# A change to a kernel

A Trainium2 kernel in raw Bass. Each change is traced through the code before it is run; then its result is given, and at the end why.

## The inputs

The reference program's inputs, by name, type and shape:

~~~text
x: float32 [8192, 128]
adj: float32 [8192, 8192]
L0_gnn_W: float32 [128, 128]
L0_ffn_gate_w: float32 [128, 8]
L0_ffn_gate_b: float32 [8]
L0_ffn_W1: float32 [8, 128, 256]
L0_ffn_b1: float32 [8, 256]
L0_ffn_W2: float32 [8, 256, 128]
L0_ffn_b2: float32 [8, 128]
L1_gnn_weight: float32 [256, 128]
L1_gnn_bias: float32 [128]
L1_ffn_Wg: float32 [128, 8]
L1_ffn_bg: float32 [8]
L1_ffn_W1: float32 [8, 128, 256]
L1_ffn_b1: float32 [8, 256]
L1_ffn_W2: float32 [8, 256, 128]
L1_ffn_b2: float32 [8, 128]
~~~

## The kernel

This version passes the check below. Parts that the changes do not touch are left out, as marked.

~~~python
from contextlib import ExitStack
import numpy as np
import concourse.bass as bass
from concourse import mybir
F32 = mybir.dt.float32
F32R = mybir.dt.float32r
ALU = mybir.AluOpType
ACT = mybir.ActivationFunctionType
AX = mybir.AxisListType
P = 128
N = 8192
D = 128
E = 8
H = 256
TOPK = 2
PW = 1024
NP = N // PW
JB = N // P
TT = PW // P
CH = 512
CT = CH // P
NC = PW // CH
RING = 4
WIDE = 2 * RING
WT = 2 * E * H // PW
UNITS = NC * E
LEAD = 3
LN_EPS = 1e-5
ROW_TILES = NP * TT * 8
def schedule(kind, tiles=JB, lead=0):
    at = {}
    def put(pos, *what):
        at.setdefault(pos, []).append(what)
    def front(s, c):
        put(s - 1, "own_sum", 1, c)
        put(s + 2, "own_turn", 1, c)
        put(s + 4, "graph_out", 1, c)
        put(s + 6, "moments", 1, c)
        put(s + 8, "normalise", 1, c)
        put(s + 10, "turn", 1, c)
        put(s + 12, "gate", 1, c)
        put(s + 14, "softmax", 1, c)
        put(s + 16, "choose", 1, c)
        put(s + 18, "weights_turn", 1, c)
    def units(s, spacing, back, c):
        for e in range(E):
            put(s + spacing * e, "unit", back, c, e)
            put(s + spacing * (e + 1), "second", back, c, e)
# ... lines 49 to 84 left out
        for k in range(tiles):
            if slots[k] == pos:
                yield ("tile", JB - tiles + k)
        if pos < JB - 1:
            yield from at.get(pos - (lead if tiles else 0), ())
        elif pos == JB - 1:
            for late in range(pos - (lead if tiles else 0), JB):
                yield from at.get(late, ())
def ahead(tiles):
    return LEAD * JB // max(tiles, 1) if tiles else 0
ORDER = ("unit", "second", "save", "add")
CLOSE = RING - 1
AFTER = {CLOSE: (("close", 0), ("saved", 0)), 7: (("degrees", 0), ("next1", 0)), 15: (("next2", 0),),
         17: (("next_hi", 0),), 23: (("next3", 0), ("next1", 1)), 31: (("next2", 1),), 33: (("next_hi", 1),),
         39: (("next3", 1), ("low_out", 0)), 43: (("low_out", 1),), 47: (("low_add", 0),), 51: (("low_add", 1),)}
def row_pass(p):
    rows = [[("row", t, c) for c in range(p, NP)] for t in range(TT)]
    cols = [[("col", jb) for jb in range(t * p, (t + 1) * p)] for t in range(TT)]
    if p == 1:
        return sum(rows, []) + sum(cols, [])
    return sum((r + c for r, c in zip(rows, cols)), [])
def index(G, jb):
    if isinstance(G, int) and G < NP:
        return LOW + sum(JB - q * TT for q in range(G)) + jb - G * TT
    return G * JB + jb
LOW = sum(p * TT for p in range(NP))
class Steps:
    def __init__(self, eng, sem):
        self.eng, self.sem, self.done, self.shift = eng, sem, 0, None
    def loop(self, var, first, per, times):
        self.shift, self.start, self.per, self.times = (var - first) * per, self.done, per, times
    def end_loop(self):
        assert self.done == self.start + self.per, (self.done - self.start, self.per)
        self.done, self.shift = self.start + self.per * self.times, None
    def wait(self, ins):
        ins.then_inc(self.sem, 1)
        self.done += 1
        self.eng.wait_ge(self.sem, self.done if self.shift is None else self.shift + self.done)
def two_layers(nc, x, adj_rows, adj_cols, w_gnn0, w_gnn1_own, w_gnn1_agg, bias_gnn1, w_experts,
               b1, b2, w_gate, b_gate, ident_in, select_in, below_in, out):
    ctx = ExitStack()
    with ctx:
        def sb(name, shape, dt=F32):
            return ctx.enter_context(nc.sbuf_tensor(name, shape, dt))
        def sem(name):
            return ctx.enter_context(nc.semaphore(name))
# ... lines 131 to 134 left out
        a_hi = sb("a_hi", [P, RING, PW], F32R)
        a_lo = sb("a_lo", [P, RING, PW], F32R)
        with nc.sbuf_tensor("early", [P, WIDE - RING, PW], F32) as early:
            pass
        w_hi = sb("w_hi", [P, WT, PW], F32R)
        w_lo = sb("w_lo", [P, WT, PW], F32R)
        xn = sb("xn", [P, TT, D])
        xt_hi = sb("xt_hi", [P, NC, CH], F32R)
        xt_lo = sb("xt_lo", [P, NC, CH], F32R)
# ... lines 144 to 156 left out
        ident = sb("ident", [P, P])
# ... lines 158 to 164 left out
        ones = sb("ones", [P, 1], F32R)
# ... lines 166 to 170 left out
        deg = sb("deg", [P, TT])
# ... lines 172 to 188 left out
        acc = ctx.enter_context(nc.psum_tensor("acc", [P, NC, CH], F32))
        hid = ctx.enter_context(nc.psum_tensor("hid", [P, 2, CH], F32))
        cwb = ctx.enter_context(nc.psum_tensor("cwb", [P, CH], F32))
        yps = ctx.enter_context(nc.psum_tensor("yps", [P, CH], F32))
        mix = ctx.enter_context(nc.psum_tensor("mix", [P, NC, CH], F32))
        consts_in = sem("consts_in")
        x_in = sem("x_in")
        landed = [sem(f"landed{i}") for i in range(WIDE)]
        consts_hi = sem("consts_hi")
        consts_lo = sem("consts_lo")
        row_sum_act = sem("row_sum_act")
        row_sum_dve = sem("row_sum_dve")
        w_hi_made = sem("w_hi_made")
        w_lo_made = sem("w_lo_made")
        a_hi_made = sem("a_hi_made")
        a_lo_made = sem("a_lo_made")
        a_used = sem("a_used")
        y_made = sem("y_made")
        y_hi_made = sem("y_hi_made")
        y_lo_made = sem("y_lo_made")
        acc_saved = sem("acc_saved")
        xn_made = sem("xn_made")
        xt_psum = sem("xt_psum")
        xt_hi_made = sem("xt_hi_made")
        xt_lo_made = sem("xt_lo_made")
# ... lines 214 to 237 left out
        deg_made = sem("deg_made")
        deg_rooted = sem("deg_rooted")
# ... lines 240 to 248 left out
        LATER = NP - 1
        def turns(G, layer, again, c):
            return G * NC + c if layer == 0 else NC * NP + (G - NP) * 2 * NC + 2 * c + again
        def tile_use(G, jb):
            before = ROW_TILES * RING // WIDE + WT - LOW
            return (before + index(G, jb)) // RING if isinstance(G, int) \
                else G * (JB // RING) + (before + jb) // RING
        def panel(t, G, layer, n=TT, first=0):
            if isinstance(G, int):
                a = (G - layer * NP) * TT + first
                return t[:, a:a + n]
            return t[:, bass.ds((G - layer * NP) * TT + first, n)]
        passes = [row_pass(p) for p in range(NP)]
        summed = {}
        for p in range(NP):
            for what, *n in passes[p]:
                if what == "row":
                    k = len(summed)
                    summed[(p, *n)] = (k % 2 == 0, k // 2 + 1)
        def wait_freed(eng, p, item):
            what, *n = item
            if what == "col":
                eng.wait_ge(a_lo_made, index_low(p, n[0]) + 1)
            else:
                by_act, count = summed[(p, *n)]
                eng.wait_ge(row_sum_act if by_act else row_sum_dve, count)
        def wide(k):
            s = k % WIDE
            return raw[:, s] if s < RING else early[:, s - RING]
        def index_low(p, jb):
            return sum(q * TT for q in range(p)) + jb
        block = ctx.enter_context(nc.Block())
        @block.sync
        def _(sp):
            sp.dma_start(xs[:], x).then_inc(x_in, 16)
            for t, src in consts:
                sp.dma_start(t[:], src).then_inc(consts_in, 16)
            for p in range(NP):
                for k, (what, *n) in enumerate(passes[p]):
# ... lines 288 to 290 left out
                    src = adj_rows[p * TT + n[0], n[1]] if what == "row" else adj_cols[p, n[0]]
                    sp.dma_start(wide(k), src).then_inc(landed[k % WIDE], 16)
            def weight_tiles(layer):
                for i in range(WT):
                    if layer == 0:
                        wait_freed(sp, NP - 1, passes[NP - 1][i - WIDE])
                    else:
                        sp.wait_ge(a_lo_made, (NP + 1) * JB - RING + i + 1)
                    sp.dma_start(raw[:, i], w_experts[layer, i]).then_inc(landed[i], 16)
            def col_tiles(G, layer, skip=0):
                for jb in range((G * TT if layer == 0 else 0), JB):
                    if jb >= skip:
                        sp.wait_ge(a_lo_made, index(G, jb) - RING + 1)
                    src = adj_cols[G - layer * NP, jb] if isinstance(G, int) else \
                        adj_cols[bass.ds(G - layer * NP, 1), jb].rearrange("o p n -> (o p) n")
                    sp.dma_start(raw[:, jb % RING], src).then_inc(landed[jb % RING], 16)
            weight_tiles(0)
            sp.wait_ge(w_lo_made, WT)
# ... lines 309 to 323 left out
        def _(pe):
            def three(o, l_hi, l_lo, r_hi, r_lo, start, stop):
                pe.matmul(o, l_hi, r_hi, start=start, stop=False)
                pe.matmul(o, l_hi, r_lo, start=False, stop=False)
                return pe.matmul(o, l_lo, r_hi, start=False, stop=stop)
            def product(jb, first, last):
                s = jb % RING
                for hi_or_lo, left in ((a_hi, y_hi), (a_lo, y_hi), (a_hi, y_lo)):
                    for c in range(NC):
                        mm = pe.matmul(acc[:, c], left[:, jb], hi_or_lo[:, s, c * CH:(c + 1) * CH],
                                       start=(first and hi_or_lo is a_hi and left is y_hi),
                                       stop=(last and left is y_lo))
                mm.then_inc(a_used, 1)
            def low_tile(p, jb):
                if jb == 0 and p > 1:
                    pe.wait_ge(acc_saved, p - 1)
                    pe.wait_ge(deg_made, p)
                if jb % CT == 0:
                    pe.wait_ge(y_lo_made, jb // CT + 1)
                pe.wait_ge(a_lo_made, index_low(p, jb) + 1)
                for part in (a_hi, a_lo):
                    for c in range(NC):
                        pe.matmul(hid[:, c], ones[:].broadcast_to([P, P]), part[:, jb % RING, c * CH:(c + 1) * CH],
                                  start=(jb == 0 and part is a_hi), stop=(jb == p * TT - 1 and part is a_lo))
                product(jb, jb == 0, jb == p * TT - 1)
            def tile(G, layer, jb, first_panel):
                first = jb == (G * TT if layer == 0 else 0)
                if first:
                    pe.wait_ge(acc_saved, G + LATER)
                if first_panel and jb % CT == 0:
                    pe.wait_ge(y_lo_made, layer * NP * NC + jb // CT + 1)
                pe.wait_ge(a_lo_made, index(G, jb) + 1)
                product(jb, first, jb == JB - 1)
            def low_out(n, c):
                pe.wait_ge(acc_saved, n + 1)
                if n > 0:
                    pe.wait_ge(low_added, (n - 1) * NC + c + 1)
                for t in range(CT):
                    mm = pe.matmul(mix[:, c, t * P:(t + 1) * P], acc_s[:, c, t * P:(t + 1) * P], wg0[:],
                                   start=True, stop=True)
                mm.then_inc(graph_psum, 1)
            def bank_free(G, c):
                if isinstance(G, int) and G == 0:
                    pe.wait_ge(low_added, (LATER - 1) * NC + c + 1)
                else:
                    pe.wait_ge(out_added, (G - 1) * NC + c + 1)
            def turn_chunk(G, layer, again, c):
                if layer == 1 and not again:
                    bank_free(G, c)
                pe.wait_ge(xn_made, turns(G, layer, again, c) + 1)
                for t in range(CT):
                    mm = pe.transpose(mix[:, c, t * P:(t + 1) * P], xn[:, c * CT + t], ident[:])
                mm.then_inc(xt_psum, 1)
            def graph_out(G, layer, c):
                pe.wait_ge(acc_saved, G + 1 + LATER)
                if layer == 0:
                    bank_free(G, c)
                if layer == 1:
                    pe.wait_ge(xt_lo_made, turns(G, 1, 0, c) + 1)
                for t in range(CT):
                    o = mix[:, c, t * P:(t + 1) * P]
                    col = slice(t * P, (t + 1) * P)
                    if layer == 1:
                        pe.matmul(o, xt_hi[:, c, col], wg1_own_hi[:], start=True, stop=False)
                        pe.matmul(o, xt_hi[:, c, col], wg1_own_lo[:], start=False, stop=False)
                        pe.matmul(o, xt_lo[:, c, col], wg1_own_hi[:], start=False, stop=False)
                    mm = pe.matmul(o, acc_s[:, c, col], (wg1_agg if layer else wg0)[:],
                                   start=(layer == 0), stop=True)
                mm.then_inc(graph_psum, 1)
            def gates(G, layer, c):
                pe.wait_ge(xt_lo_made, turns(G, layer, layer, c) + 1)
                ge = slice(layer * E, (layer + 1) * E)
                for t in range(CT):
                    col = slice(t * P, (t + 1) * P)
                    mm = three(mix[:, c, t * E:(t + 1) * E], xt_hi[:, c, col], xt_lo[:, c, col],
                               gate_hi[:, ge], gate_lo[:, ge], True, True)
                mm.then_inc(gate_psum, 1)
            def weights_turn(G, c):
                pe.wait_ge(cw_made, G * NC + c + 1)
                for t in range(CT):
                    mm = pe.transpose(mix[0:2 * E, c, t * P:(t + 1) * P], cw_pair[:, t].bitcast(F32), ident[:])
                mm.then_inc(cwt_psum, 1)
            def unit(G, layer, c, e):
                u = G * UNITS + c * E + e
# ... lines 408 to 420 left out
            def second(G, layer, c, e):
# ... lines 422 to 426 left out
                for half in range(2):
# ... lines 428 to 435 left out
                    pe.matmul(yps[:], l_hi, g_lo[:, half], start=False,
                              stop=(e == E - 1 and half == 1)).then_inc(y_done, 1)
            def add(G, c):
                pe.wait_ge(y_saved, G * NC + c + 1)
                for t in range(CT):
                    mm = pe.transpose(mix[:, c, t * P:(t + 1) * P], turn[:, t], ident[:])
                mm.then_inc(out_psum, 1)
            def run(G, kind, layer, e_layer, tiles=JB, first_panel=False):
                for what, *n in schedule(kind, tiles):
                    if what == "tile":
                        tile(G, layer, n[0], first_panel)
                        continue
                    back, c, *e = n
                    if what == "low_out":
                        low_out(LATER - 1, c)
                    if what == "own_turn" and e_layer == 1:
                        turn_chunk(G - back, 1, 0, c)
                    elif what == "graph_out":
                        graph_out(G - back, e_layer, c)
                    elif what == "turn":
                        turn_chunk(G - back, e_layer, e_layer, c)
                    elif what == "gate":
                        gates(G - back, e_layer, c)
                    elif what == "weights_turn":
                        weights_turn(G - back, c)
                    elif what == "unit":
                        unit(G - back, e_layer, c, *e)
                    elif what == "second":
                        second(G - back, e_layer, c, *e)
                    elif what == "add":
                        add(G - back, c)
            pe.wait_ge(consts_lo, 1)
            for p in range(NP):
                for k, (what, *n) in enumerate(passes[p]):
                    if what == "col":
                        low_tile(p, n[0])
                    for stage, c in AFTER.get(k, ()) if p > 1 else ():
                        if stage == "low_out":
                            low_out(p - 2, c)
            run(0, "first", 0, 0, first_panel=True)
            run(1, "second", 0, 0, JB - TT)
            for G in range(2, NP):
                run(G, "steady", 0, 0, JB - G * TT)
            run(NP, "finish", 1, 0, first_panel=True)
            pe.wait_ge(w_lo_made, 2 * WT)
            run(NP + 1, "second", 1, 1)
            with pe.Fori(NP + 2, 2 * NP) as G:
                run(G, "steady", 1, 1)
            run(2 * NP, "finish", 1, 1, tiles=0)
        @block.scalar
        def _(sc):
            def copy(o, i):
                return nc.scalar.activation(o, i, ACT.Copy)
            sc.wait_ge(consts_in, 16 * len(consts))
            copy(select_r[:], select[:])
            for full, hi, _ in splits:
                ins = copy(hi[:], full[:])
            ins.then_inc(consts_hi, 1)
            def next_y(count, p, layer, half):
                sc.wait_ge(y_made, count + 1)
                if isinstance(p, int) and p == NP and half == 0:
                    sc.wait_ge(a_used, NP * JB)
                copy(panel(y_hi, p, layer, CT, half * CT), turn[:]).then_inc(y_hi_made, 1)
            def save_low(n):
                sc.wait_ge(a_used, sum(q * TT for q in range(n + 2)))
                if n > 0:
                    sc.wait_ge(graph_psum, n * NC)
                copy(acc_s[:], acc[:]).then_inc(acc_saved, 1)
            def high(full, s, use, at, used):
                sc.wait_ge(landed[s], (use + 1) * 16)
                if used is not None:
                    sc.wait_ge(a_used, used)
                copy(a_hi[:, at], full).then_inc(a_hi_made, 1)
            for p in range(NP):
                for k, (what, *n) in enumerate(passes[p]):
                    s, use = k % WIDE, (p * JB + k) // WIDE
                    if what == "col":
                        i = index_low(p, n[0])
                        high(wide(k), s, use, i % RING, i - RING + 1 if i >= RING else None)
                    elif summed[(p, *n)][0]:
                        if n[0] == 0 and p > 1:
                            sc.wait_ge(deg_made, p - 1)
                        sc.wait_ge(landed[s], (use + 1) * 16)
                        nc.scalar.activation(wide(k), wide(k), ACT.Copy,
                                             accum_out=sums[:, p % 2, n[0], n[1]:n[1] + 1]).then_inc(row_sum_act, 1)
                    for stage, half in AFTER.get(k, ()):
                        if stage == "saved" and p > 1:
                            save_low(p - 2)
                        elif stage == "next_hi" and p > 0:
                            next_y((p - 1) * NC + half, p - 1, 0, half)
            def weights(layer):
                for i in range(WT):
                    n = ROW_TILES // WIDE if layer == 0 else tile_use(NP + 1, 0)
                    if layer == 0 and i == 0:
                        sc.wait_ge(a_lo_made, LOW)
                        sc.wait_ge(row_sum_dve, len(summed) // 2)
                    sc.wait_ge(landed[i], (n + 1) * 16)
                    copy(w_hi[:, i], raw[:, i]).then_inc(w_hi_made, 1)
            def tile(G, jb, shift):
                high(raw[:, jb % RING], jb % RING, tile_use(G, jb) + shift, jb % RING, index(G, jb) - RING + 1)
            def turned(G, layer, again, c):
                sc.wait_ge(xt_psum, turns(G, layer, again, c) + 1)
                copy(xt_hi[:, c], mix[:, c]).then_inc(xt_hi_made, 1)
            def unit(G, layer, c, e):
                start = isinstance(G, int) and G == 0 and c + e == 0
                for half in range(2):
                    v = (G * UNITS + c * E + e) * 2 + half
                    sc.wait_ge(hid_psum, v + 1)
                    if not start:
                        sc.wait_ge(g_lo_made, v - 1)
                    b = (layer, e * 2 + half)
                    nc.scalar.activation(act[:, half], hid[:, half], ACT.Gelu,
                                         bias=eb1[:, b[0], b[1]:b[1] + 1]).then_inc(gelu_made, 1)
                for half in range(2):
                    v = (G * UNITS + c * E + e) * 2 + half
                    sc.wait_ge(scaled, v + 1)
                    if not start:
                        sc.wait_ge(y_done, v - 1)
                    copy(g_hi[:, half], act[:, half]).then_inc(g_hi_made, 1)
            def save(G, c, nexts):
                sc.wait_ge(y_done, (G * UNITS + (c + 1) * E) * 2)
                if nexts is not None:
                    sc.wait_ge(y_lo_made, nexts)
                if not (isinstance(G, int) and G == 0 and c == 0):
                    sc.wait_ge(out_psum, G * NC + c)
                copy(turn[:].rearrange("p t d -> p (t d)"), yps[:]).then_inc(y_saved, 1)
            def run(G, kind, layer, e_layer, tiles=JB, shift=0):
                nexts = NP * NC if kind == "finish" and tiles else None
                for what, *n in schedule(kind, tiles, ahead(tiles)):
                    if what == "tile":
                        tile(G, n[0], shift)
                        continue
                    back, c, *e = n
                    if what == "acc":
                        sc.wait_ge(a_used, index(G - 1, JB - 1) + 1)
                        if isinstance(G, int) and G == 1:
                            sc.wait_ge(graph_psum, LATER * NC)
                        copy(acc_s[:], acc[:]).then_inc(acc_saved, 1)
                    elif what == "own_turn" and e_layer == 1:
                        turned(G - back, 1, 0, c)
                    elif what == "turn":
                        turned(G - back, e_layer, e_layer, c)
                    elif what == "gate" and e_layer == 0:
                        q = (G - back) * NC + c
                        sc.wait_ge(logits_made, q + 1)
                        nc.scalar.activation(pr[:], lg[:], ACT.Exp).then_inc(exp_made, 1)
                    elif what == "weights_turn":
                        q = (G - back) * NC + c
                        sc.wait_ge(cwt_psum, q + 1)
                        copy(cw_t[:, c], mix[0:2 * E, c]).then_inc(cwt_made, 1)
                    elif what == "unit":
                        unit(G - back, e_layer, c, *e)
                    elif what == "save":
                        save(G - back, c, nexts)
                    elif what == "next2" and kind == "finish":
                        next_y(nexts, back + NP, 1, c)
                        nexts += 1
                    elif what == "next_hi":
                        next_y((NP - 1) * NC + c, NP - 1, 0, c)
                    elif what == "saved":
                        save_low(LATER - 1)
            weights(0)
            run(0, "first", 0, 0)
            run(1, "second", 0, 0, JB - TT)
            for G in range(2, NP):
                run(G, "steady", 0, 0, JB - G * TT)
            run(NP, "finish", 1, 0)
            weights(1)
            run(NP + 1, "second", 1, 1, shift=WT // RING)
            with sc.Fori(NP + 2, 2 * NP) as G:
                run(G, "steady", 1, 1, shift=WT // RING)
            run(2 * NP, "finish", 1, 1, tiles=0)
        @block.gpsimd
        def _(pool):
            def root(t, n, made, done, count):
                pool.wait_ge(made, count + 1)
                nc.gpsimd.tensor_tensor(t[:, 0:n], t[:, 0:n], minus_half[:, 0:n], ALU.pow).then_inc(done, 1)
            def rows_of(p):
                root(deg, TT, deg_made, deg_rooted, p)
                for half in range(NC):
                    root(n_rstd, CT, next_var, next_rstd, p * NC + half)
            def rank_of(q):
                pool.wait_ge(compared, q + 1)
                eq = cmp_eq[:].rearrange("p t a b -> p t (a b)")
                nc.gpsimd.tensor_tensor(eq, eq, below[:].unsqueeze(1).broadcast_to([P, CT, E * E]),
                                        ALU.mult).then_inc(pool_step, 1)
                pool.wait_ge(pool_step, q + 1)
                nc.gpsimd.tensor_tensor(cmp_gt[:], cmp_gt[:], cmp_eq[:], ALU.add).then_inc(rank_made, 1)
            def unit(G, c, e):
                for half in range(2):
                    pool.wait_ge(g_hi_made, (G * UNITS + c * E + e) * 2 + half + 1)
                    nc.gpsimd.tensor_tensor(g_lo[:, half], act[:, half], g_hi[:, half].bitcast(F32),
                                            ALU.subtract).then_inc(g_lo_made, 1)
            def next_low(i):
                pool.wait_ge(y_hi_made, NP * NC + i + 1)
                y = slice(i * CT, (i + 1) * CT)
                nc.gpsimd.tensor_tensor(y_lo[:, y], turn[:], y_hi[:, y].bitcast(F32),
                                        ALU.subtract).then_inc(y_lo_made, 1)
            def run(G, kind, tiles=JB):
                for what, *n in schedule(kind, tiles, ahead(tiles)):
                    if what == "tile":
                        continue
                    back, c, *e = n
                    if what == "moments":
                        root(rstd, CT, token_var, token_rstd, (G - back) * NC + c)
                    elif what == "softmax":
                        rank_of((G - back) * NC + c)
                    elif what == "unit":
                        unit(G - back, c, *e)
                    elif what == "next3" and kind == "finish":
                        next_low(back * NC + c)
                    elif what == "next1" and kind == "finish":
                        root(n_rstd, CT, next_var, next_rstd, NP * NC + back * NC + c)
            nc.gpsimd.memset(minus_half[:], -0.5).then_inc(half_set, 1)
            pool.wait_ge(half_set, 1)
            with pool.Fori(0, NP) as p:
                rows_of(p)
            run(1, "second", JB - TT)
            for G in range(2, NP):
                run(G, "steady", JB - G * TT)
            run(NP, "finish")
            run(NP + 1, "second")
            with pool.Fori(NP + 2, 2 * NP) as G:
                run(G, "steady")
            run(2 * NP, "finish", tiles=0)
        @block.vector
        def _(ve):
            v = nc.vector
            steps = Steps(ve, dve_step)
            steps.wait(v.memset(ones[:].bitcast(F32), 1.0))
            ve.wait_ge(consts_hi, 1)
            for full, hi, lo in splits:
                ins = v.tensor_tensor(lo[:], full[:], hi[:].bitcast(F32), ALU.subtract)
            ins.then_inc(consts_lo, 1)
            ve.wait_ge(x_in, 16)
            def moments(p, layer, first, n, st, m, r, var_sem):
                v.memset(pad[:], 0.0)
                for t in range(n):
                    ins = v.bn_stats(st[:, t], panel(xs, p, layer, 1, first + t).rearrange("p o d -> p (o d)"))
                steps.wait(ins)
                v.memset(pad[:], 0.0)
                for t in range(n):
                    ins = v.bn_aggr(m[:, t], st[:, t])
                steps.wait(ins)
                v.tensor_scalar(r[:, 0:n], m[:, 0:n, 1], LN_EPS, None, ALU.add).then_inc(var_sem, 1)
            def next1(p, layer, half):
                moments(p, layer, half * CT, CT, n_stats, n_mv, n_rstd, next_var)
            def next2(count, p, layer, half, scale):
                ve.wait_ge(next_rstd, count + 1)
                if count > 0:
                    ve.wait_ge(y_lo_made, count)
                if scale:
                    steps.wait(v.tensor_tensor(n_rstd[:], n_rstd[:],
                                               (d_is[:, half * CT + p * TT:half * CT + p * TT + CT] if isinstance(p, int)
                                                else d_is[:, bass.ds(p * TT + half * CT, CT)]), ALU.mult))
                for t in range(CT):
                    ins = v.tensor_scalar(turn[:, t], panel(xs, p, layer, 1, half * CT + t).rearrange("p o d -> p (o d)"),
                                          n_mv[:, t, 0:1], n_rstd[:, t:t + 1], ALU.subtract, ALU.mult)
                ins.then_inc(y_made, 1)
            def next3(count, p, layer, half):
                ve.wait_ge(y_hi_made, count + 1)
                v.tensor_tensor(panel(y_lo, p, layer, CT, half * CT), turn[:],
                                panel(y_hi, p, layer, CT, half * CT).bitcast(F32),
                                ALU.subtract).then_inc(y_lo_made, 1)
            def degrees(p):
                ve.wait_ge(deg_rooted, p + 1)
                scale = d_is[:, p * TT:(p + 1) * TT] if isinstance(p, int) else d_is[:, bass.ds(p * TT, TT)]
                steps.wait(v.tensor_copy(scale, deg[:]))
            def low(full, at, i):
                ve.wait_ge(a_hi_made, i + 1)
                v.tensor_tensor(a_lo[:, at], full, a_hi[:, at].bitcast(F32),
                                ALU.subtract).then_inc(a_lo_made, 1)
            def close(p):
                for mine, done in ((True, row_sum_act), (False, row_sum_dve)):
                    ve.wait_ge(done, max(n for q, (by_act, n) in summed.items() if by_act == mine and q[0] <= p))
                if p > 0:
                    ve.wait_ge(a_used, index_low(p + 1, 0))
                    diag = act[:].rearrange("p c (t n) -> p (c t) n", n=P)
                    steps.wait(v.tensor_tensor(diag, hid[:].rearrange("p c (t n) -> p (c t) n", n=P),
                                               ident[:].unsqueeze(1).broadcast_to([P, TT, P]), ALU.mult))
                    steps.wait(v.tensor_reduce(sums[:, p % 2, :, p - 1], diag, AX.X, ALU.add))
                v.tensor_reduce(deg[:], sums[:, p % 2, :, max(p - 1, 0):], AX.X, ALU.add).then_inc(deg_made, 1)
            def low_out(p, c):
                add_rows(p, c, (p - 1) * NC + c)
                ins = v.memset(pad[:], 0.0)
                ins.then_inc(low_added, 1)
            def add_rows(G, c, count):
                ve.wait_ge(graph_psum, count + 1)
                for t in range(CT):
                    xt = xs[:, G * TT + c * CT + t]
                    col = G * TT + c * CT + t
                    ins = v.scalar_tensor_tensor(xt, mix[:, c, t * P:(t + 1) * P], d_is[:, col:col + 1], xt,
                                                 ALU.mult, ALU.add)
                steps.wait(ins)
            def after(stage, p, half):
                if stage == "degrees":
                    degrees(p)
                elif stage == "next1":
                    next1(p, 0, half)
                elif stage == "next2":
                    next2(p * NC + half, p, 0, half, True)
                elif stage == "next3":
                    next3(p * NC + half, p, 0, half)
                elif stage == "close":
                    close(p)
                elif stage == "low_add" and p > 0:
                    low_out(p, half)
            for p in range(NP):
                for k, (what, *n) in enumerate(passes[p]):
                    s, use = k % WIDE, (p * JB + k) // WIDE
                    if what == "col":
                        low(wide(k), n[0] % RING, index_low(p, n[0]))
                    elif not summed[(p, *n)][0]:
                        ve.wait_ge(landed[s], (use + 1) * 16)
                        v.tensor_reduce(sums[:, p % 2, n[0], n[1]:n[1] + 1], wide(k), AX.X,
                                        ALU.add).then_inc(row_sum_dve, 1)
                    for stage, half in AFTER.get(k, ()) if p > 0 else ():
                        after(stage, p - 1, half)
            def weights(layer):
                for i in range(WT):
                    ve.wait_ge(w_hi_made, layer * WT + i + 1)
                    v.tensor_tensor(w_lo[:, i], raw[:, i], w_hi[:, i].bitcast(F32),
                                    ALU.subtract).then_inc(w_lo_made, 1)
            def tile(G, jb):
                low(raw[:, jb % RING], jb % RING, index(G, jb))
            def turned(G, layer, again, c):
                ve.wait_ge(xt_hi_made, turns(G, layer, again, c) + 1)
                v.tensor_tensor(xt_lo[:, c], mix[:, c], xt_hi[:, c].bitcast(F32),
                                ALU.subtract).then_inc(xt_lo_made, 1)
            def own_sum(G, c):
                v.tensor_tensor(xn[:, c * CT:(c + 1) * CT], panel(y_hi, G, 1, CT, c * CT).bitcast(F32),
                                panel(y_lo, G, 1, CT, c * CT).bitcast(F32), ALU.add).then_inc(xn_made, 1)
            def graph_out(G, layer, c):
                if layer == 0:
                    add_rows(G, c, (LATER + G) * NC + c)
                    return
                ve.wait_ge(graph_psum, (LATER + G) * NC + c + 1)
                for t in range(CT):
                    m = mix[:, c, t * P:(t + 1) * P]
                    ins = v.tensor_tensor(m, m, bias1[:], ALU.add)
                steps.wait(ins)
                xt = panel(xs, G, 1, CT, c * CT).rearrange("p t d -> p (t d)")
                steps.wait(v.scalar_tensor_tensor(xt, mix[:, c], 0.0, xt, ALU.max, ALU.add))
            def normalise(G, layer, c):
                ve.wait_ge(token_rstd, G * NC + c + 1)
                for t in range(CT):
                    ins = v.tensor_scalar(xn[:, c * CT + t],
                                          panel(xs, G, layer, 1, c * CT + t).rearrange("p o d -> p (o d)"),
                                          mv[:, t, 0:1], rstd[:, t:t + 1], ALU.subtract, ALU.mult)
                ins.then_inc(xn_made, 1)
            def gates(G, layer, c):
                ve.wait_ge(gate_psum, G * NC + c + 1)
                bg = gate_b[:, layer * E:(layer + 1) * E].unsqueeze(1).broadcast_to([P, CT, E])
                steps.wait(v.tensor_tensor(lg[:], mix[:, c, 0:CT * E].rearrange("p (t e) -> p t e", e=E),
                                           bg, ALU.add))
                if layer == 0:
                    steps.wait(v.tensor_reduce(top[:], lg[:], AX.X, ALU.max))
                    v.tensor_tensor(lg[:], lg[:], top[:].unsqueeze(2).broadcast_to([P, CT, E]),
                                    ALU.subtract).then_inc(logits_made, 1)
            def softmax(G, c):
                ve.wait_ge(exp_made, G * NC + c + 1)
                steps.wait(v.tensor_reduce(top[:], pr[:], AX.X, ALU.add))
                steps.wait(v.reciprocal(inv[:], top[:]))
                steps.wait(v.tensor_tensor(pr[:], pr[:], inv[:].unsqueeze(2).broadcast_to([P, CT, E]),
                                           ALU.mult))
            def compare(score):
                other = score[:].unsqueeze(2).broadcast_to([P, CT, E, E])
                own = score[:].unsqueeze(3).broadcast_to([P, CT, E, E])
                steps.wait(v.tensor_tensor(cmp_gt[:], other, own, ALU.is_gt))
                v.tensor_tensor(cmp_eq[:], other, own, ALU.is_equal).then_inc(compared, 1)
            def choose(G, layer, c):
                ve.wait_ge(rank_made, G * NC + c + 1)
                steps.wait(v.tensor_reduce(rank[:], cmp_gt[:], AX.X, ALU.add))
                if layer == 0:
                    ins = v.scalar_tensor_tensor(cw[:], rank[:], TOPK - 0.5, pr[:], ALU.is_lt, ALU.mult)
                else:
                    ins = v.tensor_scalar(cw[:], rank[:], TOPK - 0.5, None, ALU.is_lt)
                steps.wait(ins)
                steps.wait(v.tensor_copy(cw_pair[:, :, 0:E], cw[:]))
                v.tensor_tensor(cw_pair[:, :, E:2 * E], cw[:], cw_pair[:, :, 0:E].bitcast(F32),
                                ALU.subtract).then_inc(cw_made, 1)
            def unit(G, c, e):
                u = G * UNITS + c * E + e
                for half in range(2):
                    if half == 0:
                        ve.wait_ge(cwb_psum, u + 1)
                    ve.wait_ge(gelu_made, 2 * u + half + 1)
                    v.tensor_tensor(act[:, half], act[:, half], cwb[:], ALU.mult).then_inc(scaled, 1)
            def add(G, layer, c):
                ve.wait_ge(out_psum, G * NC + c + 1)
                xt = panel(xs, G, layer, CT, c * CT).rearrange("p t d -> p (t d)")
                v.tensor_tensor(xt, xt, mix[:, c], ALU.add).then_inc(out_added, 1)
            def run(G, kind, layer, e_layer, tiles=JB):
                for what, *n in schedule(kind, tiles, ahead(tiles)):
                    if what == "tile":
                        tile(G, n[0])
                        continue
                    back, c, *e = n
                    if what == "own_sum" and e_layer == 1:
                        own_sum(G - back, c)
                    elif what == "own_turn" and e_layer == 1:
                        turned(G - back, 1, 0, c)
                    elif what == "graph_out":
                        graph_out(G - back, e_layer, c)
                    elif what == "moments":
                        moments(G - back, e_layer, c * CT, CT, stats, mv, rstd, token_var)
                    elif what == "normalise":
                        normalise(G - back, e_layer, c)
                    elif what == "turn":
                        turned(G - back, e_layer, e_layer, c)
                    elif what == "gate":
                        gates(G - back, e_layer, c)
                    elif what == "softmax":
                        if e_layer == 0:
                            softmax(G - back, c)
                        compare(lg if e_layer else pr)
                    elif what == "choose":
                        choose(G - back, e_layer, c)
                    elif what == "unit":
                        unit(G - back, c, *e)
                    elif what == "add":
                        add(G - back, e_layer, c)
                    elif kind == "first":
                        after(what, NP - 1, c)
                    elif what == "next1":
                        if back == NP - 1 and c == 0:
                            ve.wait_ge(out_added, NP * NC)
                        next1(NP + back, 1, c)
                    elif what == "next2":
                        next2((NP + back) * NC + c, NP + back, 1, c, False)
            def loop(first, layer):
                with ve.Fori(first, first + NP - 2) as G:
                    steps.loop(G, first, STEPS, NP - 2)
                    run(G, "steady", layer, layer)
                    steps.end_loop()
# ... lines 871 to 880 left out
STEPS = 18
def program(nc, shapes):
    args = [nc.dram_tensor("in_" + name, shape, F32, kind="ExternalInput").ap() for name, shape in shapes]
    out = nc.dram_tensor("out", (P, JB, D), F32, kind="ExternalOutput").ap()
    two_layers(nc, *args, out)
# ... lines 886 to 889 left out
    def lay(a):
        return np.ascontiguousarray(a)
# ... lines 892 to 925 left out
~~~

## The check

Each version is built for the chip and then run in the instruction-level simulator with its race detector on. The run must end, and the outputs must be finite and agree with the reference within bounds. A version can fail by a data race, a semaphore race, a deadlock, NaN or inf, wrong values, a read of memory that it has not written, or a refusal by the build. The simulator fills memory that was never written with NaN and refuses most reads of bytes that still belong to an earlier tile. The race detector takes semaphore waits and drains, with what follows from them, as order. Queue order serves between TensorE's matmuls and transposes, except in the row-tile case below; on another engine it does not order a compute instruction's write after an earlier compute instruction's read, whatever the distance. It also counts as data races, when nothing orders them, two engines on one PSUM bank and 32-partition quadrant, reads included; two matmuls from different row tiles of one tiling mode into one bank and quadrant; and two Pool instructions in which different Q7 cores both read or both write the same 16 partitions, the cores being counted from each operand's start partition. A wait on an engine's compute instruction covers its earlier compute instructions. Most reads of SBUF or PSUM bytes last written under another tensor's name are refused, padding included.

## Change 1, to the kernel above

~~~diff
--- before.py
+++ after.py
@@ -94,9 +94,13 @@
     return LEAD * JB // max(tiles, 1) if tiles else 0
 ORDER = ("unit", "second", "save", "add")
 CLOSE = RING - 1
-AFTER = {CLOSE: (("close", 0), ("saved", 0)), 7: (("degrees", 0), ("next1", 0)), 15: (("next2", 0),),
-         17: (("next_hi", 0),), 23: (("next3", 0), ("next1", 1)), 31: (("next2", 1),), 33: (("next_hi", 1),),
-         39: (("next3", 1), ("low_out", 0)), 43: (("low_out", 1),), 47: (("low_add", 0),), 51: (("low_add", 1),)}
+AFTER = {CLOSE: (("sum_hi", 0), ("sum_lo", 0), ("sum_cols", 0), ("saved", 0)), 6: (("close", 0),),
+         8: (("degrees_root", 0),), 9: (("degrees", 0), ("next1", 0)), 10: (("next_root", 0),), 15: (("next2", 0),),
+         17: (("next_hi", 0),), 23: (("next3", 0), ("next1", 1)), 24: (("next_root", 1),), 31: (("next2", 1),),
+         33: (("next_hi", 1),), 39: (("next3", 1), ("low_out", 0)), 43: (("low_out", 1),), 47: (("low_add", 0),),
+         51: (("low_add", 1),)}
+def by_pool(jb):
+    return jb % 5 % 2 == 0
 def row_pass(p):
     rows = [[("row", t, c) for c in range(p, NP)] for t in range(TT)]
     cols = [[("col", jb) for jb in range(t * p, (t + 1) * p)] for t in range(TT)]
@@ -198,6 +202,11 @@
         consts_lo = sem("consts_lo")
         row_sum_act = sem("row_sum_act")
         row_sum_dve = sem("row_sum_dve")
+        col_added = sem("col_added")
+        col_cleared = sem("col_cleared")
+        sum_hi_made = sem("sum_hi_made")
+        sum_lo_made = sem("sum_lo_made")
+        col_sums_psum = sem("col_sums_psum")
         w_hi_made = sem("w_hi_made")
         w_lo_made = sem("w_lo_made")
         a_hi_made = sem("a_hi_made")
@@ -265,10 +274,22 @@
                 if what == "row":
                     k = len(summed)
                     summed[(p, *n)] = (k % 2 == 0, k // 2 + 1)
+        pooled = {}
+        for p in range(NP):
+            for jb in range(p * TT):
+                if by_pool(jb):
+                    pooled[p, jb] = len(pooled) + 1
+        added = xn[:].rearrange("p t d -> p (t d)")
+        def col_sums(p, c):
+            return hid[:, c] if p % 2 == 0 else (cwb, yps)[c][:]
+        def pooled_by(p):
+            return max(n for (q, _), n in pooled.items() if q <= p)
         def wait_freed(eng, p, item):
             what, *n = item
             if what == "col":
                 eng.wait_ge(a_lo_made, index_low(p, n[0]) + 1)
+                if by_pool(n[0]):
+                    eng.wait_ge(col_added, pooled[p, n[0]])
             else:
                 by_act, count = summed[(p, *n)]
                 eng.wait_ge(row_sum_act if by_act else row_sum_dve, count)
@@ -337,15 +358,22 @@
             def low_tile(p, jb):
                 if jb == 0 and p > 1:
                     pe.wait_ge(acc_saved, p - 1)
-                    pe.wait_ge(deg_made, p)
+                    pe.wait_ge(deg_made, p - 1)
                 if jb % CT == 0:
                     pe.wait_ge(y_lo_made, jb // CT + 1)
                 pe.wait_ge(a_lo_made, index_low(p, jb) + 1)
-                for part in (a_hi, a_lo):
+                for part in () if by_pool(jb) else (a_hi, a_lo):
                     for c in range(NC):
-                        pe.matmul(hid[:, c], ones[:].broadcast_to([P, P]), part[:, jb % RING, c * CH:(c + 1) * CH],
-                                  start=(jb == 0 and part is a_hi), stop=(jb == p * TT - 1 and part is a_lo))
+                        pe.matmul(col_sums(p, c), ones[:].broadcast_to([P, P]), part[:, jb % RING, c * CH:(c + 1) * CH],
+                                  start=(jb == 1 and part is a_hi), stop=False)
                 product(jb, jb == 0, jb == p * TT - 1)
+            def sum_cols(p):
+                pe.wait_ge(sum_lo_made, p)
+                for part in (xt_hi, xt_lo):
+                    for c in range(NC):
+                        mm = pe.matmul(col_sums(p, c), ones[:].broadcast_to([P, P]), part[:, c],
+                                       start=False, stop=(part is xt_lo))
+                mm.then_inc(col_sums_psum, 1)
             def tile(G, layer, jb, first_panel):
                 first = jb == (G * TT if layer == 0 else 0)
                 if first:
@@ -446,9 +474,11 @@
                         tile(G, layer, n[0], first_panel)
                         continue
                     back, c, *e = n
-                    if what == "low_out":
+                    if what == "sum_cols":
+                        sum_cols(NP - 1)
+                    elif what == "low_out":
                         low_out(LATER - 1, c)
-                    if what == "own_turn" and e_layer == 1:
+                    elif what == "own_turn" and e_layer == 1:
                         turn_chunk(G - back, 1, 0, c)
                     elif what == "graph_out":
                         graph_out(G - back, e_layer, c)
@@ -470,7 +500,9 @@
                     if what == "col":
                         low_tile(p, n[0])
                     for stage, c in AFTER.get(k, ()) if p > 1 else ():
-                        if stage == "low_out":
+                        if stage == "sum_cols":
+                            sum_cols(p - 1)
+                        elif stage == "low_out":
                             low_out(p - 2, c)
             run(0, "first", 0, 0, first_panel=True)
             run(1, "second", 0, 0, JB - TT)
@@ -501,6 +533,9 @@
                 if n > 0:
                     sc.wait_ge(graph_psum, n * NC)
                 copy(acc_s[:], acc[:]).then_inc(acc_saved, 1)
+            def sum_hi(p):
+                sc.wait_ge(col_added, pooled_by(p))
+                copy(xt_hi[:].rearrange("p c n -> p (c n)"), added).then_inc(sum_hi_made, 1)
             def high(full, s, use, at, used):
                 sc.wait_ge(landed[s], (use + 1) * 16)
                 if used is not None:
@@ -519,7 +554,9 @@
                         nc.scalar.activation(wide(k), wide(k), ACT.Copy,
                                              accum_out=sums[:, p % 2, n[0], n[1]:n[1] + 1]).then_inc(row_sum_act, 1)
                     for stage, half in AFTER.get(k, ()):
-                        if stage == "saved" and p > 1:
+                        if stage == "sum_hi" and p > 1:
+                            sum_hi(p - 1)
+                        elif stage == "saved" and p > 1:
                             save_low(p - 2)
                         elif stage == "next_hi" and p > 0:
                             next_y((p - 1) * NC + half, p - 1, 0, half)
@@ -592,6 +629,8 @@
                         nexts += 1
                     elif what == "next_hi":
                         next_y((NP - 1) * NC + c, NP - 1, 0, c)
+                    elif what == "sum_hi":
+                        sum_hi(NP - 1)
                     elif what == "saved":
                         save_low(LATER - 1)
             weights(0)
@@ -610,10 +649,21 @@
             def root(t, n, made, done, count):
                 pool.wait_ge(made, count + 1)
                 nc.gpsimd.tensor_tensor(t[:, 0:n], t[:, 0:n], minus_half[:, 0:n], ALU.pow).then_inc(done, 1)
-            def rows_of(p):
-                root(deg, TT, deg_made, deg_rooted, p)
-                for half in range(NC):
+            def after(stage, p, half):
+                if stage == "degrees_root":
+                    root(deg, TT, deg_made, deg_rooted, p)
+                elif stage == "next_root":
                     root(n_rstd, CT, next_var, next_rstd, p * NC + half)
+            def add_col(p, k, jb):
+                if jb == 0:
+                    if p > 1:
+                        pool.wait_ge(sum_lo_made, p - 1)
+                    nc.gpsimd.memset(added, 0.0).then_inc(col_cleared, 1)
+                    pool.wait_ge(col_cleared, p)
+                else:
+                    pool.wait_ge(col_added, pooled[p, jb] - 1)
+                pool.wait_ge(landed[k % WIDE], ((p * JB + k) // WIDE + 1) * 16)
+                nc.gpsimd.tensor_tensor(added, added, wide(k), ALU.add).then_inc(col_added, 1)
             def rank_of(q):
                 pool.wait_ge(compared, q + 1)
                 eq = cmp_eq[:].rearrange("p t a b -> p t (a b)")
@@ -648,8 +698,15 @@
                         root(n_rstd, CT, next_var, next_rstd, NP * NC + back * NC + c)
             nc.gpsimd.memset(minus_half[:], -0.5).then_inc(half_set, 1)
             pool.wait_ge(half_set, 1)
-            with pool.Fori(0, NP) as p:
-                rows_of(p)
+            for p in range(NP):
+                for k, (what, *n) in enumerate(passes[p]):
+                    if what == "col" and by_pool(n[0]):
+                        add_col(p, k, n[0])
+                    for stage, half in AFTER.get(k, ()) if p > 0 else ():
+                        after(stage, p - 1, half)
+            for k in sorted(AFTER):
+                for stage, half in AFTER[k]:
+                    after(stage, NP - 1, half)
             run(1, "second", JB - TT)
             for G in range(2, NP):
                 run(G, "steady", JB - G * TT)
@@ -709,10 +766,13 @@
                 for mine, done in ((True, row_sum_act), (False, row_sum_dve)):
                     ve.wait_ge(done, max(n for q, (by_act, n) in summed.items() if by_act == mine and q[0] <= p))
                 if p > 0:
-                    ve.wait_ge(a_used, index_low(p + 1, 0))
+                    ve.wait_ge(col_sums_psum, p)
                     diag = act[:].rearrange("p c (t n) -> p (c t) n", n=P)
-                    steps.wait(v.tensor_tensor(diag, hid[:].rearrange("p c (t n) -> p (c t) n", n=P),
-                                               ident[:].unsqueeze(1).broadcast_to([P, TT, P]), ALU.mult))
+                    for c in range(NC):
+                        ins = v.tensor_tensor(diag[:, c * CT:(c + 1) * CT],
+                                              col_sums(p, c).rearrange("p (t n) -> p t n", n=P),
+                                              ident[:].unsqueeze(1).broadcast_to([P, CT, P]), ALU.mult)
+                    steps.wait(ins)
                     steps.wait(v.tensor_reduce(sums[:, p % 2, :, p - 1], diag, AX.X, ALU.add))
                 v.tensor_reduce(deg[:], sums[:, p % 2, :, max(p - 1, 0):], AX.X, ALU.add).then_inc(deg_made, 1)
             def low_out(p, c):
@@ -736,6 +796,11 @@
                     next2(p * NC + half, p, 0, half, True)
                 elif stage == "next3":
                     next3(p * NC + half, p, 0, half)
+                elif stage == "sum_lo" and p > 0:
+                    ve.wait_ge(sum_hi_made, p)
+                    v.tensor_tensor(xt_lo[:].rearrange("p c n -> p (c n)"), added,
+                                    xt_hi[:].rearrange("p c n -> p (c n)").bitcast(F32),
+                                    ALU.subtract).then_inc(sum_lo_made, 1)
                 elif stage == "close":
                     close(p)
                 elif stage == "low_add" and p > 0:
~~~

### Trace

1. Hunks in order.
- `AFTER` gains `sum_hi`, `sum_lo`, `sum_cols` at k=3, `close` moves to k=6, `degrees_root` is at 8, `degrees` at 9, `next_root` at 10 and 24. `by_pool` is new.
- Five semaphores: `col_added`, `col_cleared`, `sum_hi_made`, `sum_lo_made`, `col_sums_psum`.
- `pooled`, `added` (a view of `xn`), `col_sums` (hid for even p, cwb/yps for odd p), `pooled_by`; `wait_freed` gains a `col_added` wait.
- TensorE: `low_tile` skips pooled tiles and waits `deg_made` p-1; `sum_cols` reads xt_hi/xt_lo.
- ScalarE: `sum_hi` writes xt_hi, in the passes and in run "first".
- GpSimd: the `Fori` of roots becomes an unrolled pass loop with `add_col`, which reads `wide(k)`.
- VectorE: `close` reads `col_sums`; `sum_lo` writes xt_lo.

2. Which columns go to GpSimd? jb % 5 in {0,2,4}: 0,2,4,5,7,9,10,... So jb=1 is the first TensorE column, which agrees with `start=(jb == 1 and part is a_hi)`. The group closes with `stop=(part is xt_lo)`. Each of the four targets is a full 2 KiB bank, so no other group's start clears it.

3. Could pass p overwrite column sums still being read? `low_tile(p, 0)` waits `deg_made` p-1, the count reached by close(p-2), the last reader of that parity. For p=7, k=1..3 run jb 0..2 before sum_cols(6); they write cwb/yps while 6 sits in hid. After close(7), which reads cwb and yps, TensorE reuses them in units of run 1. Before that its tile jb=60 of run 0 waits `y_lo_made` 16, and the VectorE instruction behind that count follows close(7). Closed.

4. Who writes `added` before the first read? `add_col` at jb=0 does `memset(added, 0.0)` and waits `col_cleared` p. For p>1 it first waits `sum_lo_made` p-1; sum_lo itself waited sum_hi, so both readers are done. Each later add waits `pooled[p, jb] - 1`. xn's next writer, normalise, is on VectorE after sum_lo(7), with many `steps.wait` between.

5. Could xt_hi be rewritten under sum_cols? ACT's sum_hi(p) is at pass p+1, k=3. ACT has by then waited `a_used` for late tiles of pass p, and TensorE ran sum_cols(p-1) at k=3 of pass p, earlier on its in-order matmul stream. VectorE has waited `col_sums_psum` p-1 in close(p-1). Both writes are ordered.

6. Does the new GpSimd order deadlock? Take p=7: row at k=0, jb 0..6 at k=1..7. GpSimd at k=1 needs sum_lo_made 6; VectorE reaches sum_lo(6) after k=3, needing `a_hi_made` for jb 0..2, and ACT there needs `a_used` 165..167, which pass 6 supplies (168). sum_hi(6) needs only pass 6 adds. Then close at 6 feeds the root at GpSimd k=8, and VectorE waits at k=9. next_var is produced at 9, the root follows at 10, next2 is at 15. No cycle shows in these lines; lines 288 to 290 are left out, so the load waits of SP are taken to call `wait_freed` for the item eight earlier.

7. `add_col` reads `wide(k)`, the raw ring. Who overwrites those bytes next? Within the passes SP does, behind `wait_freed`, which carries `col_added`. But `wide(k)` for slots 4..7 is `early[:, s - RING]`, and `early` is opened and closed in `with nc.sbuf_tensor("early", [P, WIDE - RING, PW], F32) as early: pass`. Its successor is `w_hi = sb("w_hi", [P, WT, PW], F32R)`. WT = 2*8*256/1024 = 4, WIDE-RING = 4: both hold 4*1024*4 = 16384 bytes per partition, and w_hi is the next allocation after the release. So w_hi[:, i] covers slot 4+i.

8. Which last items sit there? passes[7], t=7: k=56 is row (7,7), k=57..63 are cols 49..55. Slots 4..7 hold k=60..63, jb 52..55. Pooled: 52 (52%5=2), 54 (4), 55 (0). GpSimd therefore reads early[:,0], early[:,2], early[:,3] late in pass 7.

9. Does the writer wait for those adds? ACT's `weights(0)` does `copy(w_hi[:, i], raw[:, i])` after `sc.wait_ge(a_lo_made, LOW)`, `sc.wait_ge(row_sum_dve, len(summed) // 2)` and `landed[i]`. a_lo_made LOW covers the VectorE readers of all columns, and the ACT readers are covered too since low waits `a_hi_made`. None names `col_added`. The unchanged wait was complete when only ACT and VectorE read the ring; GpSimd is a third reader.

10. Might `landed` carry the order indirectly? SP's `weight_tiles(0)` calls `wait_freed(sp, NP - 1, passes[NP - 1][i - WIDE])`: i=0 gives k=56, a row; i=1 col 49 (49%5=4, pooled); i=2 col 50, pooled; i=3 col 51, not. SP's earlier load of k=63 waited on k=55, col 48. So before w_hi[:,0], SP knows adds only to about jb 47; before w_hi[:,2] and w_hi[:,3], to jb 50. The adds of 52, 54, 55 come later in the `col_added` chain and are never reached.

11. Might ACT's sum_hi(7) cover it? It waits `pooled_by(7)`, but its call is in `run(0, "first", ...)`, after `weights(0)`. The last sum_hi before weights is sum_hi(6), at k=3 of pass 7. VectorE's sum_lo(7) is likewise in run "first". Could a_lo_made imply it by another route? low waits only a_hi_made, and high waits landed and a_used; TensorE's waits in pass 7 (y_lo_made, a_lo_made, deg_made 6, acc_saved, sum_lo_made 6, low_added) reach back at most to pass 6 adds. Nothing orders the Pool read of early[:,0] with the write of w_hi[:,0].

12. What would happen first? The race exists by missing order on every schedule. If GpSimd really lags, its add would meet bytes written as w_hi; that depends on timing. The Trainium skill's GPSIMD page puts two-input elementwise work at about half VectorE's speed, so lag is possible but not certain.

13. Remaining operands: the fp32 GpSimd adds touch only SBUF; xt_hi and xt_lo are F32R; close has one PSUM input per instruction; STEPS counts only the layer loops, whose bodies are unchanged. These raise nothing.

14. Weighing: the unordered pair, GpSimd's read of `wide(60)` (and 62, 63) against ACT's write of w_hi[:, 0] (and 2, 3), is independent of schedule. The forecast is a data race.

Verdict before the run: it fails with a data race (chance of passing: 6 in 100).

### Result

The version failed with a data race.

~~~text
RaceCondition: Single-core race (core 0)
WRITE(w_hi) without proper synchronization with prior op READ(early) which is Pool instruction #167, but this WRITE is only synchronized with Pool instructions through #164.
Prior Instruction I-18495 :  PL TensorTensor wait:S[landed4]>=1024 out=[dt.float32@xn_set:[[1024, 128], [1, 1024]]] in=[dt.float32@xn_set:[[1024, 128], [1, 1024]], dt.float32@early_set:[[4096, 128], [1, 1024]]] op=AluOpType.add  update:S[col_added]++1
[cut]
~~~

## Trying a fix

Step 9 found this fault. `landed4` at 1024 is k=60 of pass 7, so #167 adds column 52 from `early[:, 0]`. The bound #164 is three adds back, column 47, as step 10 derived. `weights(0)` must wait for every add before writing `w_hi`.

~~~diff
--- before.py
+++ after.py
@@ -567,4 +567,5 @@
                         sc.wait_ge(a_lo_made, LOW)
                         sc.wait_ge(row_sum_dve, len(summed) // 2)
+                        sc.wait_ge(col_added, pooled_by(NP - 1))
                     sc.wait_ge(landed[i], (n + 1) * 16)
                     copy(w_hi[:, i], raw[:, i]).then_inc(w_hi_made, 1)
~~~

`pooled_by(NP - 1)` is 135, the last add of column 55, so the wait covers all GpSimd reads of `early` before the first `w_hi` write, and ScalarE's order covers the other three writes. GpSimd reaches 135 on loads, pass 6 sums and pass 7 roots, none of which needs `weights(0)`, so no cycle is expected. What remains is a second fault in `run(0, "first", ...)`, whose schedule rests partly on left-out lines. Chance of passing: 85 in 100.

The patched version passed the check.

The pass confirms the missing wait and that no second fault stopped the check; the patched version was not run on a chip. The patch cures the fault and keeps the sums on GpSimd. It orders slightly more than needed: `w_hi[:, 0]` needs only the add of column 52, yet now also waits for 54 and 55, so their overlap with it is given up.

## Why change 1 failed

The check's rule decides it: a write must be ordered after an earlier read of the same bytes on another engine, whatever name the bytes then carry. The bytes are reused because `early` is released before `w_hi` is allocated.

In the passing kernel only ACT and VectorE read the ring, and the waits on `a_lo_made` and `row_sum_dve` covered them.

The Trainium skill's overview says engines synchronise only through semaphores, so a lagging add on a chip could sum weights into the degrees (not run).

The trace in hindsight. Steps 7 to 10 decided it, and they hold.

Step 1 is false in "`low_tile` skips pooled tiles": for those it skips only the column-sum matmuls, and `product` still runs.

Step 3 is false in "run jb 0..2 before sum_cols(6); they write cwb/yps": jb 0 and 2 are pooled, so only jb 1 writes there.

Step 11 is false in "reach back at most to pass 6 adds": `a_lo_made` carries `a_hi_made`, `landed` and SP's waits, so it reaches the jb 47 add of pass 7, still short of jb 52.

Step 6 took lines 288 to 290 to call `wait_freed` for the item eight earlier; the bound in the message agrees with that. The lagging add in step 12 was not seen in a run. The patched version's pass shows that no deadlock or second fault stops that check.

To carry over. When a change gives an engine a new read of a buffer whose bytes are later reallocated under another name, check that each write of those bytes under the new name is ordered, directly or through other waits, after that engine's last read of them, not only after the reads of the former readers.
